# A change to a kernel

A Trainium2 kernel in raw Bass. Each change is traced through the code before it is run; then its result is given, and at the end why.

## The inputs

From the reference program:

~~~python
kernel_name = 'mk_flamingo_gated_d1_seqx_r4_0bcec6'
~~~

The reference program's inputs, by name, type and shape:

~~~text
x: float32 [2, 512, 1024]
ctx_4096: float32 [2, 1024, 1024]
g_xattn: float32 [1]
g_ffn: float32 [1]
L0_xattn_x1_scale: float32 [1]
L0_xattn_x1_zp: float32 [1]
L0_xattn_x2_scale: float32 [1]
L0_xattn_x2_zp: float32 [1]
L0_ffn_W_base: float32 [1024, 1024]
L0_ffn_b_base: float32 [1024]
L0_ffn_W_gate: float32 [8, 1024]
L0_ffn_W_thr: float32 [1024]
L0_ffn_b_thr: float32 [1]
L0_ffn_A_w: float32 [8, 16, 1024]
L0_ffn_B_w: float32 [8, 1024, 16]
~~~

## The kernel

This version passes the check below. Parts that the changes do not touch are left out, as marked.

~~~python
from contextlib import ExitStack
import concourse.bass as bass
from concourse import mybir
# ... lines 4 to 9 stand in the diff
P = 128
ROUND = 12582912.0
QMAX = 255.0
CENTRE = 128.0
EPS = 1e-5
SCALING = 2.0
MAX_THRESHOLD = 0.125
def gated_block(nc, x, ctx_in, g_x, g_f, x1_scale, x1_zp, x2_scale, x2_zp,
                W_base, b_base, W_gate, W_thr, b_thr, A_w, B_w, out):
    B, S, D = x.shape
    O = W_base.shape[0]
    E, R, _ = A_w.shape
    assert E * R == P and O == D
    KT = D // P
    MT = S // P
    T = B * MT
    H = 512
    NH = D // H
    KH = KT // NH
    CPH = KT // 2
    CPB = NH * CPH
# ... lines 31 to 36 stand in the diff
    WH = O // P // NH
    chunks = [("ctx", c) for c in range(CPB)] + [("A", 0), ("gates", 0)]
    chunks += [("W", o) for o in range(O // P)] + [("B", 0)]
# ... lines 40 to 54 stand in the diff
            flips += [("q1", MT), ("q1", MT + 1)]
    flip_no = {key: n for n, key in enumerate(flips)}
# ... lines 57 to 65 stand in the diff
        before_in_bank[key] = last_in_bank.get(i)
        last_in_bank[i] = key
    copies = [k for k in flips if k[0] == "q1"]
    reads = [k for k in flips if k[0] != "q1"]
    split_keys = [k for k in reads if k[0] not in ("rows", "cols")]
    copy_no = {key: n for n, key in enumerate(copies)}
    read_no = {key: n for n, key in enumerate(reads)}
    split_no = {key: n for n, key in enumerate(split_keys)}
    works = [("q", t) for t in range(MT)] + [("n", 0), ("n", 1), ("q", MT), ("q", MT + 1), ("n", 2)]
    works += [("q", MT + 2), ("q", MT + 3)] + [("n", t) for t in range(3, T)]
    work_no = {key: n for n, key in enumerate(works)}
    es = ExitStack()
    with es:
        def sb(name, shape, dt=F32):
            return es.enter_context(nc.sbuf_tensor(name, shape, dt))
        def sem(name):
            return es.enter_context(nc.semaphore(name))
        xs = sb("xs", [P, T, D])
        q2 = sb("q2", [P, KT, D], BF16)
        ring = sb("ring", [P, NS, 2 * H])
        work = sb("work", [P, NW, D])
        q1 = sb("q1", [P, 2, D], BF16)
        q1T = sb("q1T", [P, KT, S], BF16)
        WTh = sb("WTh", [P, KT, WC], F32R)
        WTl = sb("WTl", [P, KT, WC], F32R)
        BTh = sb("BTh", [P, O], F32R)
        BTl = sb("BTl", [P, O], F32R)
        lnTh = sb("lnTh", [P, 2, D], F32R)
        lnTl = sb("lnTl", [P, 2, D], F32R)
        hw = sb("hw", [P, P])
        hwTh = sb("hwTh", [P, P], F32R)
        hwTl = sb("hwTl", [P, P], F32R)
        colbc = sb("colbc", [P, D])
# ... lines 99 to 105 stand in the diff
        st = sb("st", [P, 2, T, 2, 6])
        mv = sb("mv", [P, 2, T, 2])
        cf = sb("cf", [P, 2, T, 5])
        rt = sb("rt", [P, T])
        gt = sb("gt", [P, 2, 64])
        bank = [es.enter_context(nc.psum_tensor(f"bank{i}", [P, H], F32)) for i in range(8)]
        S1, Z1, S2, Z2, GX, GF, BT_ = [prm[:, i:i + 1] for i in range(7)]
        (R1, R2, TGX, TGF, SS, CA, D1, D1C, RROW, BROW, NBT, Z1D, D2) = [con[:, i:i + 1] for i in range(13)]
        s_scales = sem("s_scales")
        s_param = sem("s_param")
        s_recip = sem("s_recip")
        s_bias = sem("s_bias")
        x_loaded = [sem(f"x_loaded{t}") for t in range(T)]
        slot_loaded = [sem(f"slot_loaded{s}") for s in range(NS)]
        s_ident = sem("s_ident")
        pool_step = sem("pool_step")
        dve_step = sem("dve_step")
        act_step = sem("act_step")
        s_tanh = sem("s_tanh")
        s_const = sem("s_const")
        moments = [sem("ln1_moments"), sem("ln2_moments")]
        coefs = [sem("ln1_coefs"), sem("ln2_coefs")]
        q1_affine = sem("q1_affine")
        q1_ready = sem("q1_ready")
        ctx_affine = sem("ctx_affine")
# ... lines 131 to 136 stand in the diff
        x1_part = sem("x1_part")
        x1_ready = sem("x1_ready")
        row_added = sem("row_added")
        ln_ready = sem("ln_ready")
        g_ready = sem("g_ready")
        max_ready = sem("max_ready")
# ... lines 143 to 154 stand in the diff
        def source(key):
            kind, n = key
            dst = ring[:, slot_of[key], :]
            if kind == "ctx":
                b, h, k2 = n // CPB, n % CPB // CPH, n % CPH
                src = ctx_in[b, 2 * k2 * P:2 * (k2 + 1) * P, h * H:(h + 1) * H].rearrange("(k p) n -> p k n", p=P)
                return dst.rearrange("p (k n) -> p k n", k=2), src
            if kind == "A":
                return dst, A_w.rearrange("e r d -> (e r) d")
            if kind == "W":
                return dst, W_base[n * P:(n + 1) * P, :]
            if kind == "B":
# ... lines 167 to 169 left out
        def _(sp):
            def load_x(t):
                b, m = t // MT, t % MT
                sp.dma_start(xs[:, t, :], x[b, m * P:(m + 1) * P, :]).then_inc(x_loaded[t], 16)
            def load(n):
                key = chunks[n]
                if n >= NS:
                    old = chunks[n - NS]
                    if old[0] == "ctx":
                        sp.wait_ge(q2_ready, old[1] + 1)
                    elif old[0] == "B":
                        sp.wait_ge(b_regrouped, 1)
                    else:
                        last = (old[0], old[1], 0 if old[0] == "gates" else 1)
                        sp.wait_ge(flipped, flip_no[last] + 1)
                s = slot_of[key]
                if key[0] == "gates":
                    sp.dma_start(ring[0:E, s, :], W_gate).then_inc(slot_loaded[s], 16)
                    sp.dma_start(ring[E:E + 1, s, :], W_thr.rearrange("(a d) -> a d", a=1)).then_inc(gates_loaded, 16)
                else:
                    dst, src = source(key)
                    sp.dma_start(dst, src).then_inc(slot_loaded[s], 16)
            for t in range(MT):
                load_x(t)
            n_first = len(chunks) - CPB
            for n in range(n_first):
                if n == CPB:
                    sp.dma_start(tb[:, :], b_base.rearrange("(a d) -> a d", a=1).to_broadcast([P, O])).then_inc(s_bias, 16)
                load(n)
            for t in range(MT, T):
                load_x(t)
            for n in range(n_first, len(chunks)):
                load(n)
# ... lines 203 to 221 stand in the diff
                return src[:, :], lnTh[:, j, cols], lnTl[:, j, cols]
            if kind == "B":
                v = [t_[:, :].rearrange("k (p j) -> k j p", j=8)[:, 4 * i:4 * i + 4, :] for t_ in (BTh, BTl)]
                return src[:, :].rearrange("k (j p) -> k j p", j=4), v[0], v[1]
            if kind == "gates":
                s = src[:, 0:KT * 16].rearrange("p (k c) -> p k c", k=KT)[:, :, 0:E + 1]
                return s, WTh[:, :, P:G], WTl[:, :, P:G]
            c0 = 0 if kind == "A" else GP + n * P
            s = src[:, :].rearrange("p (k c) -> p k c", k=KH)
            return s, WTh[:, i * KH:(i + 1) * KH, c0:c0 + P], WTl[:, i * KH:(i + 1) * KH, c0:c0 + P]
        def prod_bank(h, m):
            return ((3, 4, 5, 0), (3, 4, 1, 2))[h][m]
        @block.gpsimd
        def _(pool):
            n_step = [0]
            def link(ins):
# ... lines 238 to 248 stand in the diff
                nc.gpsimd.memset(WTl[:, :, G:GP].bitcast(F32), 0.0).then_inc(s_ident, 1)
            def ln_coefs(i, t):
                pool.wait_ge(moments[i], t + 1)
                mean, var = mv[:, i, t, 0:1], mv[:, i, t, 1:2]
                ve, y, c, scale, bias = [cf[:, i, t, n:n + 1] for n in range(5)]
                link(nc.gpsimd.tensor_scalar(ve, var, EPS, None, ALU.add))
                link(nc.gpsimd.tensor_tensor(scale if i else y, ve, mhalf[:, :], ALU.pow))
                if i == 0:
                    link(nc.gpsimd.tensor_tensor(scale, y, R1, ALU.mult))
                    link(nc.gpsimd.tensor_tensor(c, mean, scale, ALU.mult))
                    nc.gpsimd.tensor_tensor(bias, Z1, c, ALU.subtract).then_inc(coefs[i], 1)
# ... lines 260 to 265 stand in the diff
                pool.wait_ge(x1_part, (b * NH + h) * MT + m + 1)
                part = xs[:, b * MT + m, h * H:(h + 1) * H]
                nc.gpsimd.tensor_tensor(part, part, colbc[:, h * H:(h + 1) * H], ALU.add).then_inc(x1_ready, 1)
            def after_product(b):
                for m in range(MT):
                    add_columns(b, 0, m)
                for m in range(MT):
                    add_columns(b, 1, m)
                    if m:
                        ln_coefs(1, b * MT + m - 1)
                ln_coefs(1, b * MT + MT - 1)
            def add_bias(t):
                pool.wait_ge(row_added, t + 1)
                nc.gpsimd.tensor_tensor(xs[:, t, :], xs[:, t, :], tb[:, :], ALU.add).then_inc(xb_ready, 1)
            pool.wait_ge(s_scales, 4 * 16)
# ... lines 281 to 286 stand in the diff
                if t == 0:
# ... lines 288 to 300 stand in the diff
                    kind, t = works[n - NW]
                    if kind == "q":
                        act.wait_ge(q1_ready, t + 1)
                    else:
                        act.wait_ge(flipped, flip_no["ln", t, 1] + 1)
                return work[:, n % NW, :]
            def affine_q1(t):
                w = work_free(("q", t))
                act.wait_ge(coefs[0], t + 1)
                nc.scalar.activation(w, xs[:, t, :], ACT.Identity, bias=cf[:, 0, t, 4:5],
# ... lines 311 to 315 left out
            def add_row_term(t):
                if t % MT == 0:
                    act.wait_ge(flip_read, read_no["rows", t // MT] + 1)
                act.wait_ge(ln_ready, t + 1)
                nc.scalar.activation(xs[:, t, :], xs[:, t, :], ACT.Identity, bias=rt[:, t:t + 1],
                                     scale=1.0).then_inc(row_added, 1)
            def copy_q1T(t):
                m = t % MT
                act.wait_ge(flipped, flip_no["q1", t] + 1)
                if t >= MT and m == 0:
                    act.wait_ge(prod_ready, NH * MT)
                nc.scalar.copy(q1T[:, :, m * P:(m + 1) * P],
                               bank[flip_bank_of["q1", t]][:, :].bitcast(BF16).rearrange("p (k c) -> p k c", k=KT)
                               ).then_inc(q1T_copied, 1)
# ... lines 330 to 336 stand in the diff
                w = work_free(("n", t))
                act.wait_ge(coefs[1], t + 1)
                nc.scalar.activation(w, xs[:, t, :], ACT.Identity, bias=cf[:, 1, t, 4:5],
                                     scale=cf[:, 1, t, 3:4]).then_inc(ln_ready, 1)
            def gate_exps(t):
                j = t % 2
                g = bank[3 * j]
                act.wait_ge(g_ready, t + 1)
                act.wait_ge(max_ready, t + 1)
# ... lines 346 to 357 stand in the diff
            for c in range(CPH):
                affine_ctx(c)
                copy_q1T(c)
            for c in range(CPH, CPB):
                affine_ctx(c)
# ... lines 363 to 372 stand in the diff
            for t in range(T):
# ... lines 374 to 384 stand in the diff
                    nc.scalar.copy(colbc[:, :].rearrange("p (j e r) -> p e j r", j=8, e=E),
                                   ring[:, slot_of["B", 0], :].rearrange("p (e j r) -> p e j r", e=E, j=8)
# ... lines 387 to 397 stand in the diff
                    split_hi(("ln", t + 1, 0))
                    split_hi(("ln", t + 1, 1))
                if t + 3 == A1_AFTER:
                    affine_q1(MT)
                    affine_q1(MT + 1)
                if t + 2 == A1_AFTER:
                    for c in range(CPB, CPB + 2):
                        affine_ctx(c)
                    copy_q1T(MT)
# ... lines 407 to 409 left out
                    for c in range(CPB + 2, CPB + 5):
                        affine_ctx(c)
                if t + 1 == A1_AFTER:
                    for c in range(CPB + 5, 2 * CPB):
                        affine_ctx(c)
        @block.vector
        def _(dve):
            n_step = [0]
            def link(ins):
                n_step[0] += 1
                ins.then_inc(dve_step, 1)
                dve.wait_ge(dve_step, n_step[0])
            def ln_moments(i, t):
                if i == 0:
                    dve.wait_ge(x_loaded[t], 16)
                for h in range(NH):
                    if i == 1:
                        b, m = t // MT, t % MT
                        dve.wait_ge(x1_ready, (b * NH + h) * MT + m + 1)
                    ins = nc.vector.bn_stats(st[:, i, t, h, :], xs[:, t, h * H:(h + 1) * H])
                    ins.then_inc(dve_step, 1)
                    n_step[0] += 1
                dve.wait_ge(dve_step, n_step[0])
                nc.vector.bn_aggr(mv[:, i, t, :], st[:, i, t, :, :].rearrange("p a b -> p (a b)")).then_inc(moments[i], 1)
            def round_q1(t):
                dve.wait_ge(q1_affine, t + 1)
                w = work[:, work_no["q", t] % NW, :]
                link(nc.vector.tensor_scalar(w, w, QMAX, 0.0, ALU.min, ALU.max))
                if t >= 2:
                    dve.wait_ge(flipped, flip_no["q1", t - 2] + 1)
                nc.vector.tensor_scalar(q1[:, t % 2, :], w, ROUND, ROUND + CENTRE,
                                        ALU.add, ALU.subtract).then_inc(q1_ready, 1)
            def round_ctx(c):
                b, h, k2 = c // CPB, c % CPB // CPH, c % CPH
                dve.wait_ge(ctx_affine, c + 1)
# ... lines 445 to 451 stand in the diff
                                        ROUND, ROUND + CENTRE, ALU.add, ALU.subtract).then_inc(q2_ready, 1)
            def row_term(b):
                dve.wait_ge(flipped, flip_no["rows", b] + 1)
                nc.vector.tensor_scalar(rt[:, b * MT:(b + 1) * MT], bank[flip_bank_of["rows", b]][:, 0:MT], RROW, BROW,
                                        ALU.mult, ALU.add).then_inc(flip_read, 1)
            def col_term(b, h):
                dve.wait_ge(flipped, flip_no["cols", b, h] + 1)
                if b:
# ... lines 460 to 467 stand in the diff
                    nc.vector.scalar_tensor_tensor(out=part, in0=bank[prod_bank(h, m)][:, :], scalar=CA, in1=part,
                                                   op0=ALU.mult, op1=ALU.add).then_inc(x1_part, 1)
            def split_lo(key):
                dve.wait_ge(flip_hi, split_no[key] + 1)
                src, hi, lo = split_views(key)
                nc.vector.tensor_tensor(lo, src, hi.bitcast(F32), ALU.subtract).then_inc(flip_read, 1)
            def gate_max(t):
                j = t % 2
                dve.wait_ge(g_ready, t + 1)
                link(nc.vector.tensor_reduce(gt[:, j, 0:1], bank[3 * j][:, P:P + E], AX.X, ALU.max))
                nc.vector.tensor_scalar(gt[:, j, 1:2], gt[:, j, 0:1], -1.0, None, ALU.mult).then_inc(max_ready, 1)
            def gate_weights(t):
# ... lines 480 to 482 left out
                link(nc.vector.tensor_scalar(g[:, 3:4], g[:, 2:3], 1.0, None, ALU.add))
                link(nc.vector.reciprocal(g[:, 5:7], g[:, 3:5]))
                link(nc.vector.tensor_scalar(g[:, 7:8], g[:, 5:6], MAX_THRESHOLD, None, ALU.mult))
                link(nc.vector.tensor_scalar(g[:, 16:16 + E], g[:, 8:8 + E], g[:, 6:7], g[:, 7:8],
                                             ALU.mult, ALU.subtract))
                link(nc.vector.tensor_scalar(g[:, 24:24 + E], g[:, 16:16 + E], 0.0, 0.0, ALU.max, ALU.add,
                                             accum_out=g[:, 32:33]))
                link(nc.vector.tensor_scalar(g[:, 33:34], g[:, 32:33], 0.0, g[:, 32:33], ALU.is_equal, ALU.add))
                link(nc.vector.reciprocal(g[:, 34:35], g[:, 33:34]))
# ... lines 492 to 515 stand in the diff
            nc.vector.reciprocal(R2, S2).then_inc(s_recip, 1)
            for t in range(1, MT):
                ln_moments(0, t)
            round_q1(0)
            round_q1(1)
            round_ctx(0)
            round_q1(2)
            round_q1(3)
            round_ctx(1)
            round_ctx(2)
            link(nc.vector.tensor_scalar(D1, Z1, -1.0, CENTRE, ALU.mult, ALU.add))
            link(nc.vector.tensor_scalar(D2, Z2, -1.0, CENTRE, ALU.mult, ALU.add))
            link(nc.vector.tensor_tensor(SS, S1, S2, ALU.mult))
# ... lines 529 to 531 left out
            round_ctx(6)
            round_ctx(7)
            dve.wait_ge(s_param, 3 * 16)
            dve.wait_ge(s_tanh, 2)
            link(nc.vector.tensor_tensor(CA, SS, TGX, ALU.mult))
            link(nc.vector.tensor_tensor(D1C, CA, D1, ALU.mult))
            link(nc.vector.tensor_tensor(RROW, CA, D2, ALU.mult))
            link(nc.vector.tensor_tensor(Z1D, RROW, D1, ALU.mult))
# ... lines 540 to 574 stand in the diff
                if t + 3 == A1_AFTER:
                    for m in range(MT, T):
                        ln_moments(0, m)
                if t + 2 == A1_AFTER:
                    round_q1(MT)
                    round_q1(MT + 1)
                    for c in range(CPB, CPB + 2):
                        round_ctx(c)
                    round_q1(MT + 2)
                    round_q1(MT + 3)
                    round_ctx(CPB + 2)
                if t + 1 == A1_AFTER:
                    for c in range(CPB + 3, CPB + 8):
                        round_ctx(c)
# ... lines 589 to 596 stand in the diff
        @block.tensor
        def _(pe):
            mm = nc.tensor.matmul
            def flip_bank(key):
                old = before_in_bank[key]
                if old and old in copy_no:
                    pe.wait_ge(q1T_copied, copy_no[old] + 1)
                elif old:
                    pe.wait_ge(flip_read, read_no[old] + 1)
                return bank[flip_bank_of[key]]
            def flip_q1(t):
                pe.wait_ge(q1_ready, t + 1)
                pb = flip_bank(("q1", t))[:, :].bitcast(BF16)
                for k in range(KT):
                    ins = nc.tensor.transpose(pb[:, k * P:(k + 1) * P], q1[:, t % 2, k * P:(k + 1) * P], idb[:, :])
                ins.then_inc(flipped, 1)
            def row_sums(b):
                pe.wait_ge(q1T_copied, (b + 1) * MT)
                pb = flip_bank(("rows", b))
                for m in range(MT):
                    for k in range(KT):
# ... lines 618 to 631 stand in the diff
                        ins = mm(bank[prod_bank(h, m)][:, :], q1T[:, k, m * P:(m + 1) * P],
# ... lines 633 to 638 stand in the diff
                if i == 0:
                    arrived(pe, (kind, n))
                for k in range(KH):
                    ins = nc.tensor.transpose(pb[:, k * P:(k + 1) * P], s[:, (i * KH + k) * P:(i * KH + k + 1) * P],
                                              idf[:, :])
                ins.then_inc(flipped, 1)
            def flip_gates():
                arrived(pe, ("gates", 0))
                pe.wait_ge(gates_loaded, 16)
                pb = flip_bank(("gates", 0, 0))
                for k in range(KT):
                    ins = nc.tensor.transpose(pb[:, k * 16:k * 16 + E + 1],
                                              ring[0:E + 1, slot_of["gates", 0], k * P:(k + 1) * P],
                                              idf[0:E + 1, 0:E + 1])
                ins.then_inc(flipped, 1)
            def flip_B(i):
                pb = flip_bank(("B", 0, i))
                pe.wait_ge(b_regrouped, 1)
                for j in range(4):
                    ins = nc.tensor.transpose(pb[:, j * P:(j + 1) * P], colbc[:, (4 * i + j) * P:(4 * i + j + 1) * P],
                                              idf[:, :])
                ins.then_inc(flipped, 1)
            def flip_ln(t):
                pe.wait_ge(ln_ready, t + 1)
                s = work[:, work_no["n", t] % NW, :]
                for i in range(NH):
                    pb = flip_bank(("ln", t, i))
                    for k in range(KH):
# ... lines 667 to 748 stand in the diff
                moe(t)
_INS = ['x', 'ctx_4096', 'g_xattn', 'g_ffn', 'L0_xattn_x1_scale', 'L0_xattn_x1_zp', 'L0_xattn_x2_scale',
        'L0_xattn_x2_zp', 'L0_ffn_W_base', 'L0_ffn_b_base', 'L0_ffn_W_gate', 'L0_ffn_W_thr', 'L0_ffn_b_thr',
        'L0_ffn_A_w', 'L0_ffn_B_w']
def kernel(**inputs):
    import numpy as _np
    import concourse.bacc as _bacc
    from concourse import mybir as _mybir
# ... lines 757 to 759 left out
    for name in _INS:
        a = _np.ascontiguousarray(inputs[name])
        arrays[f"in_{name}_dram"] = a
        args.append(nc.dram_tensor(f"in_{name}_dram", a.shape, _mybir.dt.from_np(a.dtype), kind="ExternalInput").ap())
    shape = inputs['x'].shape
    args.append(nc.dram_tensor("out_0_dram", shape, _mybir.dt.float32, kind="ExternalOutput").ap())
# ... lines 766 to 768 left out
~~~

## The check

Each version is built for the chip and then run in the instruction-level simulator with its race detector on. The run must end, and the outputs must be finite and agree with the reference within bounds. A version can fail by a data race, a semaphore race, a deadlock, NaN or inf, wrong values, a read of memory that it has not written, or a refusal by the build. The simulator fills memory that was never written with NaN and refuses most reads of bytes that still belong to an earlier tile.

## Change 1, to the kernel above

~~~diff
--- before.py
+++ after.py
@@ -4,6 +4,7 @@
 F32 = mybir.dt.float32
 F32R = mybir.dt.float32r
 BF16 = mybir.dt.bfloat16
+FP16 = mybir.dt.float16
 ALU = mybir.AluOpType
 ACT = mybir.ActivationFunctionType
 AX = mybir.AxisListType
@@ -31,6 +32,10 @@
     G = P + E + 1
     GP = G + G % 2
     WC = GP + O
+    NP = 3
+    step = -(-WC // (2 * NP)) * 2
+    piece = [(i * step, min((i + 1) * step, WC)) for i in range(NP)]
+    outp = [(max(GP - a, 0), max(a - GP, 0), b - max(a, GP)) for a, b in piece]
     NS = 6
     NW = 3
     A1_AFTER = 3
@@ -40,15 +45,16 @@
     chunks += [("ctx", c) for c in range(CPB, B * CPB)]
     slot_of = {key: n % NS for n, key in enumerate(chunks)}
     turn_of = {key: n // NS + 1 for n, key in enumerate(chunks)}
-    flips = [("q1", t) for t in range(MT)] + [("rows", 0), ("cols", 0, 0), ("cols", 0, 1)]
+    flips = [("q1", t) for t in range(MT)] + [("rows", 0), ("cols", 0, 0)]
     early = [("A", 0, 0), ("A", 0, 1), ("gates", 0, 0)] + [("W", o, i) for o in range(WH) for i in range(NH)]
     late = [("W", o, i) for o in range(WH, O // P) for i in range(NH)] + [("B", 0, 0), ("B", 0, 1)]
-    flips += early + [("ln", 0, 0), ("ln", 0, 1)] + late
+    flips += early + [("cols", 0, 1)] + late[:6] + [("ln", 0, 0), ("ln", 0, 1)] + late[6:]
     for t in range(T):
         if t == A1_AFTER:
             flips += [("rows", 1), ("cols", 1, 0), ("cols", 1, 1)]
         if t + 1 == A1_AFTER:
             flips += [("q1", MT + 2), ("q1", MT + 3)]
+        flips += [("hw", t, 0)]
         if t + 1 < T:
             flips += [("ln", t + 1, 0), ("ln", t + 1, 1)]
         if t + 2 == A1_AFTER:
@@ -57,9 +63,9 @@
     flip_bank_of, before_in_bank, last_in_bank = {}, {}, {}
     for n, key in enumerate(flips):
         if key in early:
-            i = (6, 7, 3, 4, 5, 0, 1, 2)[early.index(key) % 8]
+            i = (7, 5, 0)[early.index(key) % 3]
         elif key in late:
-            i = (3, 4, 5, 6, 7)[late.index(key) % 5]
+            i = (5, 6, 7, 0, 5, 6, 7, 5, 6, 7)[late.index(key)]
         else:
             i = 6 + sum(k not in early and k not in late for k in flips[:n]) % 2
         flip_bank_of[key] = i
@@ -99,7 +105,9 @@
         tb = sb("tb", [P, O])
         idf = sb("idf", [P, P])
         idb = sb("idb", [P, P], BF16)
-        ones_b = sb("ones_b", [P, P], BF16)
+        ones_b = sb("ones_b", [P, 2], BF16)
+        ones_h = sb("ones_h", [P, P], FP16)
+        colacc = sb("colacc", [P, H], FP16)
         mhalf = sb("mhalf", [P, 1])
         prm = sb("prm", [P, 8])
         con = sb("con", [P, 16])
@@ -131,6 +139,7 @@
         q2_ready = sem("q2_ready")
         flipped = sem("flipped")
         flip_hi = sem("flip_hi")
+        col_added = sem("col_added")
         flip_read = sem("flip_read")
         q1T_copied = sem("q1T_copied")
         prod_ready = sem("prod_ready")
@@ -143,12 +152,9 @@
         exp_ready = sem("exp_ready")
         hw_ready = sem("hw_ready")
         b_regrouped = sem("b_regrouped")
-        hw_flipped = sem("hw_flipped")
-        hw_hi = sem("hw_hi")
-        hw_lo = sem("hw_lo")
-        base_half = sem("base_half")
+        base_part = sem("base_part")
         xb_ready = sem("xb_ready")
-        out_half = sem("out_half")
+        out_part = sem("out_part")
         gates_loaded = sem("gates_loaded")
         s_stored = sem("s_stored")
         block = es.enter_context(nc.Block())
@@ -203,19 +209,20 @@
             for t in range(T):
                 b, m = t // MT, t % MT
                 if t < T - 1:
-                    sp.wait_ge(out_half, NH * (t + 1))
+                    sp.wait_ge(out_part, NP * (t + 1))
                     sp.dma_start(out[b, m * P:(m + 1) * P, :], xs[:, t, :]).then_inc(s_stored, 16)
                 else:
-                    for h in range(NH):
-                        sp.wait_ge(out_half, NH * t + h + 1)
-                        sp.dma_start(out[b, m * P:(m + 1) * P, h * H:(h + 1) * H],
-                                     xs[:, t, h * H:(h + 1) * H]).then_inc(s_stored, 16)
-            sp.wait_ge(s_stored, 16 * (T - 1 + NH))
+                    for i, (_, c, n) in enumerate(outp):
+                        sp.wait_ge(out_part, NP * t + i + 1)
+                        sp.dma_start(out[b, m * P:(m + 1) * P, c:c + n], xs[:, t, c:c + n]).then_inc(s_stored, 16)
+            sp.wait_ge(s_stored, 16 * (T - 1 + NP))
         def arrived(eng, key):
             eng.wait_ge(slot_loaded[slot_of[key]], 16 * turn_of[key])
         def split_views(key):
             kind, n, i = key
             src = bank[flip_bank_of[key]]
+            if kind == "hw":
+                return src[:, 0:P], hwTh[:, :], hwTl[:, :]
             if kind == "ln":
                 j = n % 2
                 cols = slice(i * H, (i + 1) * H)
@@ -238,11 +245,15 @@
                 n_step[0] += 1
                 ins.then_inc(pool_step, 1)
                 pool.wait_ge(pool_step, n_step[0])
+            for i, p in enumerate((x1_scale, x1_zp, x2_scale, x2_zp)):
+                pool.dma_start(prm[:, i:i + 1], p.rearrange("(a d) -> a d", a=1).to_broadcast([P, 1])
+                               ).then_inc(s_scales, 16)
             link(nc.gpsimd.memset(idf[:, :], 0.0))
             link(nc.gpsimd.affine_select(out=idf[:, :], in_=idf[:, :], compare_op=ALU.not_equal, fill=1.0,
                                          base=0, pattern=[[-1, P]], channel_multiplier=1))
             nc.gpsimd.tensor_copy(idb[:, :], idf[:, :]).then_inc(s_ident, 1)
             nc.gpsimd.memset(ones_b[:, :], 1.0).then_inc(s_ident, 1)
+            nc.gpsimd.memset(ones_h[:, :], 1.0).then_inc(s_ident, 1)
             link(nc.gpsimd.memset(mhalf[:, :], -0.5))
             if GP > G:
                 nc.gpsimd.memset(WTh[:, :, G:GP].bitcast(F32), 0.0).then_inc(s_ident, 1)
@@ -260,6 +271,21 @@
                 else:
                     link(nc.gpsimd.tensor_tensor(c, mean, scale, ALU.mult))
                     nc.gpsimd.tensor_scalar(bias, c, -1.0, None, ALU.mult).then_inc(coefs[i], 1)
+            n_add = [0]
+            def sum_k(c):
+                b, h, k2 = c // CPB, c % CPB // CPH, c % CPH
+                pool.wait_ge(q2_ready, c + 1)
+                tiles = [q2[:, 2 * k2 + i, h * H:(h + 1) * H] for i in range(2)]
+                if k2 == 0:
+                    if c:
+                        pool.wait_ge(flipped, flip_no["cols", (c - 1) // CPB, (c - 1) % CPB // CPH] + 1)
+                    nc.gpsimd.tensor_tensor(colacc[:, :], tiles[0], tiles[1], ALU.add).then_inc(col_added, 1)
+                    n_add[0] += 1
+                else:
+                    for tile in tiles:
+                        pool.wait_ge(col_added, n_add[0])
+                        nc.gpsimd.tensor_tensor(colacc[:, :], colacc[:, :], tile, ALU.add).then_inc(col_added, 1)
+                        n_add[0] += 1
             def add_columns(b, h, m):
                 if m == 0:
                     pool.wait_ge(flip_read, read_no["cols", b, h] + 1)
@@ -281,6 +307,8 @@
             pool.wait_ge(s_recip, 1)
             for m in range(MT):
                 ln_coefs(0, m)
+            for c in range(CPB):
+                sum_k(c)
             after_product(0)
             pool.wait_ge(s_const, 2)
             for t in range(T):
@@ -288,13 +316,15 @@
                     for m in range(MT, T):
                         ln_coefs(0, m)
                 if t == A1_AFTER:
+                    for c in range(CPB, 2 * CPB):
+                        sum_k(c)
                     after_product(1)
                 add_bias(t)
         @block.scalar
         def _(act):
-            for i, p in enumerate((x1_scale, x1_zp, x2_scale, x2_zp, g_x, g_f, b_thr)):
-                act.dma_start(prm[:, i:i + 1], p.rearrange("(a d) -> a d", a=1).to_broadcast([P, 1])
-                              ).then_inc(s_scales if i < 4 else s_param, 16)
+            for i, p in enumerate((g_x, g_f, b_thr)):
+                act.dma_start(prm[:, 4 + i:5 + i], p.rearrange("(a d) -> a d", a=1).to_broadcast([P, 1])
+                              ).then_inc(s_param, 16)
             def work_free(key):
                 n = work_no[key]
                 if n >= NW:
@@ -330,7 +360,9 @@
             def split_hi(key):
                 act.wait_ge(flipped, flip_no[key] + 1)
                 if key[0] == "ln" and key[1] >= 2:
-                    act.wait_ge(base_half, NH * (key[1] - 1))
+                    act.wait_ge(base_part, NP * (key[1] - 1))
+                if key[0] == "hw" and key[1]:
+                    act.wait_ge(base_part, NP * key[1])
                 src, hi, _ = split_views(key)
                 nc.scalar.copy(hi, src).then_inc(flip_hi, 1)
             def normalise(t):
@@ -346,12 +378,6 @@
                 nc.scalar.activation(gt[:, j, 2:3], g[:, G - 1:G], ACT.Exp, bias=NBT, scale=-1.0).then_inc(exp_ready, 1)
                 nc.scalar.activation(gt[:, j, 8:8 + E], g[:, P:P + E], ACT.Exp, bias=gt[:, j, 1:2],
                                      accum_out=gt[:, j, 4:5]).then_inc(exp_ready, 1)
-            def hw_split_hi(t):
-                j = t % 2
-                act.wait_ge(hw_flipped, t + 1)
-                if t:
-                    act.wait_ge(base_half, NH * t)
-                nc.scalar.copy(hwTh[:, :], bank[3 * j][:, 256:256 + P]).then_inc(hw_hi, 1)
             for t in range(MT):
                 affine_q1(t)
             act.wait_ge(s_recip, 2)
@@ -363,10 +389,11 @@
             act.wait_ge(s_param, 3 * 16)
             nc.scalar.activation(TGX, GX, ACT.Tanh).then_inc(s_tanh, 1)
             nc.scalar.activation(TGF, GF, ACT.Tanh).then_inc(s_tanh, 1)
-            for key in early:
+            for key in early + late[:4]:
                 split_hi(key)
-                if key == ("W", 0, 1):
-                    normalise(0)
+            normalise(0)
+            split_hi(late[4])
+            split_hi(late[5])
             act.wait_ge(s_const, 2)
             split_hi(("ln", 0, 0))
             split_hi(("ln", 0, 1))
@@ -374,11 +401,7 @@
                 if t + 1 < T and t + 1 != MT:
                     normalise(t + 1)
                 if t == 0:
-                    for key in late[:2]:
-                        split_hi(key)
-                gate_exps(t)
-                if t == 0:
-                    for key in late[2:8]:
+                    for key in late[6:8]:
                         split_hi(key)
                     arrived(act, ("B", 0))
                     act.wait_ge(x1_ready, NH * MT)
@@ -387,11 +410,12 @@
                                    ).then_inc(b_regrouped, 1)
                     split_hi(late[8])
                     split_hi(late[9])
+                gate_exps(t)
                 add_row_term(t)
                 if t + 1 == A1_AFTER:
                     copy_q1T(MT + 2)
                     copy_q1T(MT + 3)
-                hw_split_hi(t)
+                split_hi(("hw", t, 0))
                 if t + 1 == MT:
                     normalise(t + 1)
                 if t + 1 < T:
@@ -445,7 +469,7 @@
                 s = ring[:, slot_of["ctx", c], :]
                 link(nc.vector.tensor_scalar(s, s, QMAX, 0.0, ALU.min, ALU.max))
                 if b:
-                    dve.wait_ge(flipped, flip_no["cols", 0, h] + 1)
+                    dve.wait_ge(col_added, (h + 1) * (KT - 1))
                     dve.wait_ge(prod_ready, (h + 1) * MT)
                 nc.vector.tensor_scalar(q2[:, 2 * k2:2 * k2 + 2, h * H:(h + 1) * H],
                                         s.rearrange("p (k n) -> p k n", k=2),
@@ -460,8 +484,10 @@
                     dve.wait_ge(x1_ready, (h + 1) * MT)
                 nc.vector.tensor_scalar(colbc[:, h * H:(h + 1) * H], bank[flip_bank_of["cols", b, h]][:, :], D1C, None,
                                         ALU.mult).then_inc(flip_read, 1)
-            def add_product(b, h):
+            def add_product(b, h, col_term):
                 for m in range(MT):
+                    if m == 2:
+                        col_term(b, h)
                     n = (b * NH + h) * MT + m
                     dve.wait_ge(prod_ready, n + 1)
                     part = xs[:, b * MT + m, h * H:(h + 1) * H]
@@ -492,24 +518,19 @@
                 link(nc.vector.tensor_scalar(g[:, 40:40 + E], g[:, 24:24 + E], g[:, 34:35], SCALING,
                                              ALU.mult, ALU.mult))
                 if t:
-                    dve.wait_ge(hw_flipped, t)
+                    dve.wait_ge(flipped, flip_no["hw", t - 1, 0] + 1)
                 nc.vector.tensor_tensor(hw[:, :].rearrange("p (e r) -> p e r", e=E),
                                         bank[3 * j][:, 0:P].rearrange("p (e r) -> p e r", e=E),
                                         g[:, 40:40 + E].unsqueeze(2).to_broadcast([P, E, R]),
                                         ALU.mult).then_inc(hw_ready, 1)
-            def hw_split_lo(t):
-                j = t % 2
-                dve.wait_ge(hw_hi, t + 1)
-                nc.vector.tensor_tensor(hwTl[:, :], bank[3 * j][:, 256:256 + P], hwTh[:, :].bitcast(F32),
-                                        ALU.subtract).then_inc(hw_lo, 1)
             def finish(t):
                 j = t % 2
                 dve.wait_ge(xb_ready, t + 1)
-                for h in range(NH):
-                    dve.wait_ge(base_half, NH * t + h + 1)
-                    part = xs[:, t, h * H:(h + 1) * H]
-                    nc.vector.scalar_tensor_tensor(out=part, in0=bank[3 * j + 1 + h][:, :], scalar=TGF, in1=part,
-                                                   op0=ALU.mult, op1=ALU.add).then_inc(out_half, 1)
+                for i, (a, c, n) in enumerate(outp):
+                    dve.wait_ge(base_part, NP * t + i + 1)
+                    part = xs[:, t, c:c + n]
+                    nc.vector.scalar_tensor_tensor(out=part, in0=bank[3 * j + i][:, a:a + n], scalar=TGF, in1=part,
+                                                   op0=ALU.mult, op1=ALU.add).then_inc(out_part, 1)
             ln_moments(0, 0)
             dve.wait_ge(s_scales, 4 * 16)
             nc.vector.reciprocal(R1, S1).then_inc(s_recip, 1)
@@ -540,35 +561,32 @@
             link(nc.vector.tensor_scalar(BROW, Z1D, float(D), None, ALU.mult))
             link(nc.vector.tensor_scalar(NBT, BT_, -1.0, None, ALU.mult))
             row_term(0)
-            col_term(0, 0)
-            add_product(0, 0)
-            col_term(0, 1)
-            add_product(0, 1)
+            add_product(0, 0, col_term)
+            for key in early:
+                split_lo(key)
+            add_product(0, 1, col_term)
+            split_lo(late[0])
+            split_lo(late[1])
             ln_moments(1, 0)
+            split_lo(late[2])
+            split_lo(late[3])
             dve.wait_ge(s_bias, 16)
             nc.vector.tensor_scalar(tb[:, :], tb[:, :], TGF, None, ALU.mult).then_inc(s_const, 2)
-            for key in early:
-                split_lo(key)
-                if key == ("W", 0, 1):
-                    ln_moments(1, 1)
+            split_lo(late[4])
+            split_lo(late[5])
+            ln_moments(1, 1)
             split_lo(("ln", 0, 0))
             split_lo(("ln", 0, 1))
+            for key in late[6:]:
+                split_lo(key)
+            ln_moments(1, 2)
+            ln_moments(1, 3)
             for t in range(T):
                 if t and t != A1_AFTER:
                     finish(t - 1)
-                if t == 0:
-                    for key in late[:2]:
-                        split_lo(key)
                 gate_max(t)
-                if t == 0:
-                    split_lo(late[2])
                 gate_weights(t)
-                if t == 0:
-                    for key in late[3:]:
-                        split_lo(key)
-                    ln_moments(1, 2)
-                    ln_moments(1, 3)
-                hw_split_lo(t)
+                split_lo(("hw", t, 0))
                 if t + 1 < T:
                     split_lo(("ln", t + 1, 0))
                     split_lo(("ln", t + 1, 1))
@@ -589,8 +607,7 @@
                     finish(t)
                     row_term(1)
                     for h in range(NH):
-                        col_term(1, h)
-                        add_product(1, h)
+                        add_product(1, h, col_term)
                     for m in range(MT, T):
                         ln_moments(1, m)
             finish(T - 1)
@@ -618,14 +635,17 @@
                         ins = mm(pb[:, m:m + 1], q1T[:, k, m * P:(m + 1) * P], ones_b[:, 0:1],
                                  start=(k == 0), stop=(k == KT - 1))
                 ins.then_inc(flipped, 1)
-            def product(b, h):
-                sums = flip_bank(("cols", b, h))
+            def product(b, h, weights=()):
+                weights = list(weights)
                 for k in range(KT):
                     if k % 2 == 0:
                         pe.wait_ge(q2_ready, (b * NH + h) * CPH + k // 2 + 1)
-                    ins = mm(sums[:, :], ones_b[:, :], q2[:, k, h * H:(h + 1) * H], start=(k == 0), stop=(k == KT - 1))
-                    if k == KT - 1:
-                        ins.then_inc(flipped, 1)
+                    if weights and k == 2:
+                        pe.wait_ge(x1_part, MT)
+                    if weights and k >= 2:
+                        for _ in range(2):
+                            if weights:
+                                flip_weight(weights.pop(0))
                     for m in ((2, 3, 0, 1) if h and k == 0 else range(MT)):
                         if k == 0 and h == 1 and m < 2:
                             pe.wait_ge(x1_part, b * NH * MT + m + 1)
@@ -633,6 +653,16 @@
                                  q2[:, k, h * H:(h + 1) * H], start=(k == 0), stop=(k == KT - 1))
                         if k == KT - 1:
                             ins.then_inc(prod_ready, 1)
+            def column_sums(b, h):
+                pe.wait_ge(col_added, (b * NH + h + 1) * (KT - 1))
+                mm(flip_bank(("cols", b, h))[:, :], ones_h[:, :], colacc[:, :], start=True, stop=True).then_inc(flipped, 1)
+            def flip_weight(key):
+                if key[0] == "gates":
+                    flip_gates()
+                elif key[0] == "B":
+                    flip_B(key[2])
+                else:
+                    flip_weights(*key)
             def flip_weights(kind, n, i):
                 pb = flip_bank((kind, n, i))
                 s = ring[:, slot_of[kind, n], :]
@@ -667,82 +697,73 @@
                         ins = nc.tensor.transpose(pb[:, k * P:(k + 1) * P],
                                                   s[:, (i * KH + k) * P:(i * KH + k + 1) * P], idf[:, :])
                     ins.then_inc(flipped, 1)
-            def gates(t):
+            def combined(t, i):
                 j = t % 2
-                pe.wait_ge(flip_read, read_no["ln", t, 1] + 1)
+                a, b = piece[i]
+                o = bank[3 * j + i][:, 0:b - a]
                 for k in range(KT):
                     hi, lo = lnTh[:, j, k * P:(k + 1) * P], lnTl[:, j, k * P:(k + 1) * P]
-                    o = bank[3 * j][:, 0:GP]
-                    mm(o, hi, WTh[:, k, 0:GP], start=(k == 0), stop=False)
-                    mm(o, hi, WTl[:, k, 0:GP], start=False, stop=False)
-                    ins = mm(o, lo, WTh[:, k, 0:GP], start=False, stop=(k == KT - 1))
-                ins.then_inc(g_ready, 1)
-            def base(t, h, k):
-                j = t % 2
-                hi, lo = lnTh[:, j, k * P:(k + 1) * P], lnTl[:, j, k * P:(k + 1) * P]
-                o, cols = bank[3 * j + 1 + h][:, :], slice(GP + h * H, GP + (h + 1) * H)
-                mm(o, hi, WTh[:, k, cols], start=(k == 0), stop=False)
-                mm(o, hi, WTl[:, k, cols], start=False, stop=False)
-                mm(o, lo, WTh[:, k, cols], start=False, stop=False)
+                    mm(o, hi, WTh[:, k, a:b], start=(k == 0), stop=False, skip_group_check=True)
+                    mm(o, hi, WTl[:, k, a:b], start=False, stop=False, skip_group_check=True)
+                    ins = mm(o, lo, WTh[:, k, a:b], start=False, stop=(k == KT - 1), skip_group_check=True)
+                if i == 0:
+                    ins.then_inc(g_ready, 1)
             def flip_hw(t):
-                j = t % 2
                 pe.wait_ge(hw_ready, t + 1)
-                nc.tensor.transpose(bank[3 * j][:, 256:256 + P], hw[:, :], idf[:, :]).then_inc(hw_flipped, 1)
+                pb = flip_bank(("hw", t, 0))
+                nc.tensor.transpose(pb[:, 0:P], hw[:, :], idf[:, :]).then_inc(flipped, 1)
             def moe(t):
                 j = t % 2
-                pe.wait_ge(hw_lo, t + 1)
+                pe.wait_ge(flip_read, read_no["hw", t, 0] + 1)
                 hi, lo = hwTh[:, :], hwTl[:, :]
-                for h in range(NH):
-                    o, cols = bank[3 * j + 1 + h][:, :], slice(h * H, (h + 1) * H)
-                    mm(o, hi, BTh[:, cols], start=False, stop=False)
-                    mm(o, hi, BTl[:, cols], start=False, stop=False)
-                    mm(o, lo, BTh[:, cols], start=False, stop=True).then_inc(base_half, 1)
-            pe.wait_ge(s_ident, 2 + 2 * (GP > G))
+                for i, (a, c, n) in enumerate(outp):
+                    o = bank[3 * j + i][:, a:a + n]
+                    mm(o, hi, BTh[:, c:c + n], start=False, stop=False, skip_group_check=True)
+                    mm(o, hi, BTl[:, c:c + n], start=False, stop=False, skip_group_check=True)
+                    mm(o, lo, BTh[:, c:c + n], start=False, stop=True, skip_group_check=True).then_inc(base_part, 1)
+            pe.wait_ge(s_ident, 3 + 2 * (GP > G))
             for t in range(MT):
                 flip_q1(t)
             row_sums(0)
-            for h in range(NH):
-                product(0, h)
-            pe.wait_ge(x1_part, NH * MT)
-            flip_weights("A", 0, 0)
-            flip_weights("A", 0, 1)
-            flip_gates()
-            for o in range(WH):
-                for i in range(NH):
-                    flip_weights("W", o, i)
+            product(0, 0)
+            column_sums(0, 0)
+            pe.wait_ge(x1_part, 2)
+            product(0, 1, early)
+            column_sums(0, 1)
+            for key in late[:6]:
+                flip_weight(key)
             flip_ln(0)
-            pe.wait_ge(flip_read, read_no[early[-1]] + 1)
+            for key in late[6:]:
+                flip_weight(key)
+            pe.wait_ge(flip_read, read_no[late[3]] + 1)
             for t in range(T):
                 if t == A1_AFTER:
                     row_sums(1)
-                    pe.wait_ge(hw_lo, t)
-                    pe.wait_ge(out_half, NH * (t - 1))
+                    pe.wait_ge(out_part, NP * (t - 1))
+                    pe.wait_ge(out_part, NP * (t - 1) + 1)
                     product(1, 0)
-                    pe.wait_ge(out_half, NH * t)
+                    column_sums(1, 0)
+                    pe.wait_ge(out_part, NP * t)
                     product(1, 1)
+                    column_sums(1, 1)
                     pe.wait_ge(x1_part, 2 * NH * MT)
                 if t >= 2:
-                    pe.wait_ge(out_half, NH * (t - 1))
+                    pe.wait_ge(out_part, NP * (t - 1))
                 if t == 1:
                     pe.wait_ge(flip_read, read_no[late[-1]] + 1)
-                gates(t)
-                for k in range(KT):
-                    base(t, 0, k)
-                    if t == 0:
-                        flip_weights(*late[k])
+                pe.wait_ge(flip_read, read_no["ln", t, 1] + 1)
+                combined(t, 0)
                 if t == 0:
-                    flip_B(0)
-                    flip_B(1)
+                    pe.wait_ge(flip_read, read_no[late[-1]] + 1)
+                    pe.wait_ge(x1_part, NH * MT)
+                combined(t, 1)
                 if t + 1 == A1_AFTER:
                     flip_q1(MT + 2)
                     flip_q1(MT + 3)
                 flip_hw(t)
                 if t + 1 < T:
                     flip_ln(t + 1)
-                if t == 0:
-                    pe.wait_ge(flip_read, read_no[late[-1]] + 1)
-                for k in range(KT):
-                    base(t, 1, k)
+                combined(t, 2)
                 if t + 2 == A1_AFTER:
                     flip_q1(MT)
                     flip_q1(MT + 1)
~~~

### Trace

1. Hunks in order.
- FP16 alias; NP=3 pieces `piece`/`outp` replace the gates and two base halves.
- `flips` order and `flip_bank_of` change; "hw" becomes a flip; early in banks 7,5,0, late in 5,6,7,0.
- `ones_b` shrinks to 2 columns; `ones_h` and `colacc` (fp16) are new.
- `col_added`, `base_part`, `out_part` are added; `hw_flipped`, `hw_hi`, `hw_lo`, `base_half`, `out_half` go.
- SP stores by `out_part`.
- Pool: issues the four scale DMAs, memsets `ones_h`, runs `sum_k`.
- ACT: `split_hi` takes hw; late splits and `gate_exps` move.
- DVE: `col_term` moves inside `add_product`; splits are reordered; `finish` has three pieces.
- PE: `column_sums`, interleaved early flips, `combined`, `flip_hw`, `moe`.

2. Shapes. MT=4, T=8, D=1024, KT=8, CPB=8. With E=8: G=137, GP=138, WC=1162, step=194*2=388. Pieces are (0,388), (388,776), (776,1162); `outp` is (138,0,250), (0,250,388), (0,638,386). Columns sum to 1024, all widths are even and at most 512, so each fits one bank.

3. Space, in bytes per partition. xs 32768, q2 16384, ring 24576, work 12288, q1 4096, q1T 8192, WTh/WTl 74368, BTh/BTl 8192, lnT 16384, three hw 1536, colbc 4096, tb 4096, idf/idb 768, ones_b 4, ones_h 256, colacc 1024, and small ones 1860. The sum is 210888. The Trainium skill's SBUF page gives about 208 KiB usable (212992), so about 2 KB remains, which also covers small padding.

4. Are the counters still in issue order? `flips`: q1 0-3, rows0, cols00, 11 early, cols01, late[:6], ln0, late[6:], then hw0, ln1, and so on. PE: flips, `row_sums(0)`, `column_sums(0,0)`, `product(0,1, early)` (two per k for k=2..7, 12 places for 11), `column_sums(0,1)`, late[:6], `flip_ln(0)`, late[6:]. At t=1 the list has hw1, ln2, q4, q5; at t=2 q6, q7, hw2, ln3; at t=3 rows1, cols10, cols11, hw3. PE issues exactly these. DVE's `flip_read` follows the same list without q1: row_term, col_term(0,0) at m=2, early, col_term(0,1), late 0..5, ln0, late 6..9, hw0. ACT's `flip_hi` is early, late[:4], late[4], late[5], ln0, late[6:10], hw0, ln1. All three agree.

5. Do early flips in banks 5 and 0 hit product (0,0), which used 3,4,5,0? At k=2 PE runs `pe.wait_ge(x1_part, MT)`: all four h=0 products have been read. Open groups of h=1 are in banks 3,4,1,2, so the flips clear none of their bits. Bank 7's earlier cols00 is closed by `flip_bank`.

6. Can that wait deadlock? x1_part 3 needs `col_term(0,0)`, so flipped cols00, which PE issues before product(0,1). That needs col_added 7. Pool adds 1+2+2+2=7=KT-1 per half, before `after_product(0)`. sum_k(4) waits for q2_ready 5 and flipped cols00 only. For h=1, col_term needs `column_sums(0,1)`, col_added 14, given by sum_k(7). No cycle.

7. colacc and q2 lifetimes. Overwrites at c=4, 8, 12 wait for cols00, cols01, cols10. PE reads after col_added 7, 14, 21, 28. Each in-place add waits `col_added, n_add[0]`. q2's second-batch write waits `col_added, (h+1) * (KT - 1)` for Pool and prod_ready for PE; the old cols wait covered a PE read that no longer exists.

8. Are the values exact? q2 holds integers from -128 to 127; eight sum to at most 1024 in magnitude, exact in fp16. The PE accumulates in fp32 against ones. Pool reads SBUF only and the ordinary path computes in fp32. `ones_h` is counted: idb, ones_b, ones_h and two pad memsets give 5 = `3 + 2 * (GP > G)`.

9. Startup chain of late flips. late[4] in bank 5 needs late[0] read; late[5] in bank 6 needs late[1] read; DVE does both before `ln_moments(1, 0)`. ACT does hi of late[:4] before `normalise(0)`, so the hi copies of late 0-3 do not wait on moments. normalise(0) needs Pool `ln_coefs(1,0)`, reached after add_columns(0,1,1). ln00 in bank 7 needs late[2], ln01 in bank 6 late[5]; late[6] in 7 needs ln00. B regroup needs x1_ready 8; Pool's add(1,3) follows ln_coefs(1,1), which needs `ln_moments(1,1)`, placed before late[6:]. It resolves.

10. First trip. `combined(0,0)` uses bank 0; its last flip is late[3], waited on before the loop, which also implies every early weight split. It reads columns 0..387, that is A, gates, pad, W0 and part of W1. Piece 1 reaches W4, bank 1; PE waits for late[-1] and `x1_part, NH * MT`. Piece 2 follows. At t=1 banks 3,4,5 are free by the same waits.

11. Accumulation. Each piece starts its own bank once with k=0; `moe` adds with start=False on columns whose bits are set. By the skill's PSUM page a start clears the whole bank, so a transpose into bank 3j would be dangerous; hw now goes to banks 6/7. Gate reads of bank 3j end before hw_ready, which `flip_hw` and hence `moe` wait for. finish reads bank 3j+i after its base_part while PE writes the next bank.

12. Reuse. combined(t) waits out_part 3(t-1), i.e. finish(t-2). hwTh waits base_part 3t = moe(t-1); lnTh for n waits 3(n-1) = moe(n-2). hw waits flipped hw(t-1). The removed hw_lo waits guarded bank columns no longer used.

13. Middle, t=3. Product(1,0) needs banks 3,4,5 (out_part 6) and 0 (out_part 7); product(1,1) needs 1,2 (out_part 9). DVE runs finish(2) before row_term(1), with Pool's add_bias(2) ahead of sum_k(8). cols10 in bank 7 follows ln31, cols11 in bank 6 follows rows1; both are read beforehand by DVE. x1_part 16 then frees all product banks.

14. Last trip. SP waits 22, 23, 24 and stores 250, 388, 386 columns; s_stored reaches 16*(7+3). Scale DMAs still give 64 on s_scales, the others 48 on s_param.

15. No fault stands. The riskiest new access is the early flips into banks 5 and 0 during product(0,1), closed by `pe.wait_ge(x1_part, MT)`. Remaining doubt lies in the 2 KB of spare SBUF and the mixed bf16/fp16 adds on Pool. A pass is expected.

Verdict before the run: it passes the check (chance of passing: 86 in 100).

### Result

The version passed the check.

## Why change 1 passed

A near version failed with a data race:

~~~text
PsumBankConflict: PSUM bank conflict (core 0): PE WRITE(bank5) and the earlier DVE READ(bank5) both use PSUM bank 5, partitions 0-31, and nothing orders them: the earlier instruction is DVE instruction #52 and engine PE is only synchronized with DVE instructions through #51.
[cut]
~~~

From that version to this one:

~~~diff
--- before.py
+++ after.py
@@ -641,4 +641,6 @@
                     if k % 2 == 0:
                         pe.wait_ge(q2_ready, (b * NH + h) * CPH + k // 2 + 1)
+                    if weights and k == 2:
+                        pe.wait_ge(x1_part, MT)
                     if weights and k >= 2:
                         for _ in range(2):
~~~

The place most likely to break is the set of weight transposes now issued inside `product(0, 1, early)`. `early` takes banks `(7, 5, 0)`, and banks 5 and 0 hold the sums of product (0, 0) for m=2 and m=3, since `prod_bank` gives (3, 4, 5, 0) for h=0. `flip_bank` looks only at earlier flips, so ("A", 0, 1), the first flip in bank 5, gets no wait from it.

The line `pe.wait_ge(x1_part, MT)` at k=2 keeps it right. The four h=0 `scalar_tensor_tensor` reads each raise `x1_part`, so at 4 all those banks have been read.

The near version lacks that line. Its PE had waited for `x1_part` 2 only, and ("A", 0, 0) in bank 7 waits for the `flip_read` of ("cols", 0, 0). `add_product` calls `col_term` just before m=2. So DVE #51 is likely `col_term(0, 0)` and #52 the m=2 read of bank 5, hit by the ("A", 0, 1) transpose; the message names neither.

The rule comes from the message, and the skill's PSUM page agrees: two engines on one bank and quadrant must be ordered. In the kernel before the change, `pe.wait_ge(x1_part, NH * MT)` preceded every weight flip. The near version on a chip: not run.

The trace in hindsight. The forecast was right. Step 5 decided it: it put the early flips of banks 5 and 0 against product (0, 0) and closed them with the line whose absence made the near version fail. Step 6 rightly showed that this wait cannot deadlock, because `col_term(0, 0)` needs only ("cols", 0, 0), issued before product (0, 1). No step that the verdict rests on proved false, but the last sentence of step 12 is too broad: of the two removed `hw_lo` waits, the one in `moe` guarded `hwTh` and `hwTl`, not bank columns, and `pe.wait_ge(flip_read, read_no["hw", t, 0] + 1)` takes its place. The space sum of 210888 bytes, the pieces of 250, 388 and 386 columns, and the banks of steps 9 and 13 recount correctly. Step 2 took E=8, which the input list gives as the first dimension of `L0_ffn_A_w`. The pass settles, for the build and simulator only, the doubts about spare SBUF and the mixed bf16 and fp16 adds on Pool.

To carry over. When transposes into PSUM are moved among the matmuls of a product, check each target bank against every earlier user, accumulators included, because a helper such as `flip_bank` may know only the earlier flips.
